# Attention score operands repacked: both head groups share one 102-row contraction, with zero-padded K stacks and a full-height value product

A Trainium2 kernel in raw Bass, reviewed for correctness before it was run.

## The reference

~~~python
import numpy as np
import jax
import jax.numpy as jnp
def _softmax(x, axis=-1):
    return jax.nn.softmax(x, axis=axis)
def _gelu(x):
    return jax.nn.gelu(x, approximate=True)
def _silu(x):
    return jax.nn.silu(x)
def _sigmoid(x):
    return jax.nn.sigmoid(x)
def _layernorm(x, axis=-1, eps=1e-05):
    m = jnp.mean(x, axis=axis, keepdims=True)
    v = jnp.var(x, axis=axis, keepdims=True)
    return (x - m) / jnp.sqrt(v + eps)
def _scatter_add(tgt, idx, src, axis=0):
    return tgt.at[idx].add(src)
def _segment_sum(src, seg, n):
    return jax.ops.segment_sum(src, seg, n)
kernel_name = 'mk_decoder_preln_d1_seqx_r8_217c9c'
def setup_inputs(seed: int=0):
    np.random.seed(seed)
    _w = jnp.asarray
    def _rec_inputs():
        import jax
        import jax.numpy as jnp
        _rk = jax.random.key(seed)
        x = -0.0002928 + 1 * jax.random.normal(jax.random.fold_in(_rk, 1), (64, 128, 128), jnp.float32)
        _lenS = 128 - jax.random.randint(jax.random.fold_in(_rk, 7), (64,), 0, max(1, 128 // 4) + 1, jnp.int32)
        _lenS2 = 77 - jax.random.randint(jax.random.fold_in(_rk, 8), (64,), 0, max(1, 77 // 4) + 1, jnp.int32)
        _ctx_1024P = jax.random.normal(jax.random.fold_in(_rk, 11), (64, 16, 128), jnp.float32)
        _ctx_1024c = jax.random.dirichlet(jax.random.fold_in(_rk, 511), 0.3 * jnp.ones((16,), jnp.float32), (64, 77))
        _ctx_1024t = jnp.einsum('bsk,bkd->bsd', _ctx_1024c, _ctx_1024P)
        _ctx_1024t = _ctx_1024t * jax.lax.rsqrt(jnp.mean(jnp.square(_ctx_1024t)) + 1e-12) * 0.953939
        ctx_1024 = -1.39393e-06 + 0.999914 * (_ctx_1024t + 0.3 * jax.random.normal(jax.random.fold_in(_rk, 611), (64, 77, 128), jnp.float32))
        _validS = jnp.arange(128)[None, :] < _lenS[:, None]
        _validS2 = jnp.arange(77)[None, :] < _lenS2[:, None]
        _causal = jnp.tril(jnp.ones((128, 128), dtype=bool))
        mask_BxSxS2_if1 = jnp.where(jnp.ones((64, 128, 77), dtype=bool), 1, 0).astype(jnp.int32)
        return (x, ctx_1024, mask_BxSxS2_if1)
    x, ctx_1024, mask_BxSxS2_if1 = _rec_inputs()
    def _L0_attn_setup():
        import jax, jax.numpy as jnp
        import numpy as np
        NUM_HEADS = 16
        key = jax.random.key(seed)
        ks = jax.random.split(key, 6)
        B, S, D = (2, 256, 128)
        x = jax.random.normal(ks[0], (B, S, D), dtype=jnp.float32)
        s = 1.0 / np.sqrt(D)
        Wq = jax.random.normal(ks[1], (D, D), dtype=jnp.float32) * s
        Wk = jax.random.normal(ks[2], (D, D), dtype=jnp.float32) * s
        Wv = jax.random.normal(ks[3], (D, D), dtype=jnp.float32) * s
        Wff = jax.random.normal(ks[4], (D, D), dtype=jnp.float32) * s
        bff = jax.random.normal(ks[5], (D,), dtype=jnp.float32) * 0.01
        return {'x': x, 'Wq': Wq, 'Wk': Wk, 'Wv': Wv, 'Wff': Wff, 'bff': bff}
    _L0_attn_all = _L0_attn_setup()
    _L0_attn_in = {k: v for k, v in _L0_attn_all.items() if k in ('Wq', 'Wk', 'Wv', 'Wff', 'bff')}
    del _L0_attn_all
    def _L0_xattn_setup():
        import jax, jax.numpy as jnp
        import numpy as np
        NUM_HEADS = 16
        D_MODEL = 128
        D_K = D_MODEL // NUM_HEADS
        def _split_heads(x):
            B, S, _ = x.shape
            return x.reshape(B, S, NUM_HEADS, D_K).transpose(0, 2, 1, 3)
        key = jax.random.key(seed)
        ks = jax.random.split(key, 12)
        B, S = (2, 256)
        scale = 1.0 / np.sqrt(D_MODEL)
        inp = {'query': jax.random.normal(ks[0], (B, S, D_MODEL), jnp.float32), 'key': jax.random.normal(ks[1], (B, S, D_MODEL), jnp.float32), 'value': jax.random.normal(ks[2], (B, S, D_MODEL), jnp.float32), 'mask': jnp.ones((B, S, S), jnp.int32), 'Wq': jax.random.normal(ks[3], (D_MODEL, D_MODEL), jnp.float32) * scale, 'bq': jax.random.normal(ks[4], (D_MODEL,), jnp.float32) * scale, 'Wk': jax.random.normal(ks[5], (D_MODEL, D_MODEL), jnp.float32) * scale, 'bk': jax.random.normal(ks[6], (D_MODEL,), jnp.float32) * scale, 'Wv': jax.random.normal(ks[7], (D_MODEL, D_MODEL), jnp.float32) * scale, 'bv': jax.random.normal(ks[8], (D_MODEL,), jnp.float32) * scale, 'Wo': jax.random.normal(ks[9], (D_MODEL, D_MODEL), jnp.float32) * scale, 'bo': jax.random.normal(ks[10], (D_MODEL,), jnp.float32) * scale}
        return inp
    _L0_xattn_all = _L0_xattn_setup()
    _L0_xattn_in = {k: v for k, v in _L0_xattn_all.items() if k in ('Wq', 'bq', 'Wk', 'bk', 'Wv', 'bv', 'Wo', 'bo')}
    del _L0_xattn_all
    def _L0_ffn_setup():
        import jax, jax.numpy as jnp
        import numpy as np
        EPS = 1e-12
        def _l2norm(v):
            n = jnp.sqrt(jnp.sum(v * v, axis=-1, keepdims=True))
            return v / jnp.maximum(n, EPS)
        key = jax.random.key(seed)
        ks = jax.random.split(key, 6)
        B, S, D, F, E = (2, 256, 128, 512, 8)
        std = 0.02
        return {'x': jax.random.normal(ks[0], (B, S, D), jnp.float32), 'Wp': jax.random.normal(ks[1], (D, D), jnp.float32) * (1.0 / np.sqrt(D)), 'sim_matrix': jax.random.normal(ks[2], (E, D), jnp.float32) * std, 'temperature': jnp.asarray(1.0, jnp.float32), 'W1': jax.random.normal(ks[3], (E, D, F), jnp.float32) * (1.0 / np.sqrt(D)), 'b1': jnp.zeros((E, F), jnp.float32), 'W2': jax.random.normal(ks[4], (E, F, D), jnp.float32) * (1.0 / np.sqrt(F)), 'b2': jnp.zeros((E, D), jnp.float32)}
    _L0_ffn_all = _L0_ffn_setup()
    _L0_ffn_in = {k: v for k, v in _L0_ffn_all.items() if k in ('Wp', 'sim_matrix', 'temperature', 'W1', 'b1', 'W2', 'b2')}
    del _L0_ffn_all
    return {'x': x, 'ctx_1024': ctx_1024, 'mask_BxSxS2_if1': mask_BxSxS2_if1, 'L0_attn_Wq': _L0_attn_in['Wq'], 'L0_attn_Wk': _L0_attn_in['Wk'], 'L0_attn_Wv': _L0_attn_in['Wv'], 'L0_attn_Wff': _L0_attn_in['Wff'], 'L0_attn_bff': _L0_attn_in['bff'], 'L0_xattn_Wq': _L0_xattn_in['Wq'], 'L0_xattn_bq': _L0_xattn_in['bq'], 'L0_xattn_Wk': _L0_xattn_in['Wk'], 'L0_xattn_bk': _L0_xattn_in['bk'], 'L0_xattn_Wv': _L0_xattn_in['Wv'], 'L0_xattn_bv': _L0_xattn_in['bv'], 'L0_xattn_Wo': _L0_xattn_in['Wo'], 'L0_xattn_bo': _L0_xattn_in['bo'], 'L0_ffn_Wp': _L0_ffn_in['Wp'], 'L0_ffn_sim_matrix': _L0_ffn_in['sim_matrix'], 'L0_ffn_temperature': _L0_ffn_in['temperature'], 'L0_ffn_W1': _L0_ffn_in['W1'], 'L0_ffn_b1': _L0_ffn_in['b1'], 'L0_ffn_W2': _L0_ffn_in['W2'], 'L0_ffn_b2': _L0_ffn_in['b2']}
def reference(x, ctx_1024, mask_BxSxS2_if1, L0_attn_Wq, L0_attn_Wk, L0_attn_Wv, L0_attn_Wff, L0_attn_bff, L0_xattn_Wq, L0_xattn_bq, L0_xattn_Wk, L0_xattn_bk, L0_xattn_Wv, L0_xattn_bv, L0_xattn_Wo, L0_xattn_bo, L0_ffn_Wp, L0_ffn_sim_matrix, L0_ffn_temperature, L0_ffn_W1, L0_ffn_b1, L0_ffn_W2, L0_ffn_b2):
    import jax
    import jax.numpy as jnp
    def _L0_attn_ref(x, Wq, Wk, Wv, Wff, bff):
        import jax, jax.numpy as jnp
        import numpy as np
        NUM_HEADS = 16
        B, S, D = x.shape
        H = NUM_HEADS
        Dh = D // H
        q = x @ Wq.T * (1.0 / jnp.sqrt(jnp.asarray(D, x.dtype)))
        k = x @ Wk.T
        v = x @ Wv.T
        q = q.reshape(B, S, H, Dh)
        k = k.reshape(B, S, H, Dh)
        v = v.reshape(B, S, H, Dh)
        scores = jnp.einsum('bqhd,bkhd->bhqk', q, k)
        attn = jax.nn.softmax(scores, axis=-1)
        out = jnp.einsum('bhqk,bkhd->bqhd', attn, v).reshape(B, S, D)
        return out @ Wff.T + bff
    def _L0_xattn_ref(query, key, value, mask, Wq, bq, Wk, bk, Wv, bv, Wo, bo):
        import jax, jax.numpy as jnp
        import numpy as np
        NUM_HEADS = 16
        D_MODEL = 128
        D_K = D_MODEL // NUM_HEADS
        def _split_heads(x):
            B, S, _ = x.shape
            return x.reshape(B, S, NUM_HEADS, D_K).transpose(0, 2, 1, 3)
        q = _split_heads(query @ Wq.T + bq)
        k = _split_heads(key @ Wk.T + bk)
        v = _split_heads(value @ Wv.T + bv)
        scores = jnp.einsum('bhqd,bhkd->bhqk', q, k) / np.sqrt(D_K)
        scores = jnp.where(mask[:, None, :, :] == 0, jnp.float32(-1000000000.0), scores)
        p_attn = jax.nn.softmax(scores, axis=-1)
        attn = jnp.einsum('bhqk,bhkd->bhqd', p_attn, v)
        B, _, S, _ = attn.shape
        x = attn.transpose(0, 2, 1, 3).reshape(B, S, D_MODEL)
        return x @ Wo.T + bo
    def _L0_ffn_ref(x, Wp, sim_matrix, temperature, W1, b1, W2, b2):
        import jax, jax.numpy as jnp
        import numpy as np
        EPS = 1e-12
        def _l2norm(v):
            n = jnp.sqrt(jnp.sum(v * v, axis=-1, keepdims=True))
            return v / jnp.maximum(n, EPS)
        E = sim_matrix.shape[0]
        top_k = 2
        proj = jnp.einsum('bsd,ed->bse', x, Wp)
        pn = _l2norm(proj)
        sn = _l2norm(sim_matrix)
        gate_scores = jnp.einsum('bsd,ed->bse', pn, sn) / temperature
        top_v, top_i = jax.lax.top_k(gate_scores, top_k)
        gate_probs = jax.nn.softmax(top_v, axis=-1)
        comb = jnp.sum(jax.nn.one_hot(top_i, E, dtype=x.dtype) * gate_probs[..., None], axis=-2)
        h = jax.nn.gelu(jnp.einsum('bsd,edf->ebsf', x, W1) + b1[:, None, None, :], approximate=False)
        eo = jnp.einsum('ebsf,efd->ebsd', h, W2) + b2[:, None, None, :]
        out = jnp.einsum('ebsd,bse->bsd', eo, comb)
        return out
    x = x + _L0_attn_ref(_layernorm(x, axis=-1), L0_attn_Wq, L0_attn_Wk, L0_attn_Wv, L0_attn_Wff, L0_attn_bff)
    x = x + _L0_xattn_ref(_layernorm(x, axis=-1), ctx_1024, ctx_1024, mask_BxSxS2_if1, L0_xattn_Wq, L0_xattn_bq, L0_xattn_Wk, L0_xattn_bk, L0_xattn_Wv, L0_xattn_bv, L0_xattn_Wo, L0_xattn_bo)
    x = x + _L0_ffn_ref(_layernorm(x, axis=-1), L0_ffn_Wp, L0_ffn_sim_matrix, L0_ffn_temperature, L0_ffn_W1, L0_ffn_b1, L0_ffn_W2, L0_ffn_b2)
    return x
_drawn_inputs = setup_inputs
def setup_inputs(seed=0):
    import zlib
    import numpy as np
    out = dict(_drawn_inputs(seed))
    spreads = {'L0_ffn_b1': (0.0, 0.1), 'L0_ffn_b2': (0.0, 0.1)}
    factors = {}
    for name, (base, spread) in spreads.items():
        noise = np.random.default_rng([zlib.crc32(name.encode()), seed]).standard_normal(out[name].shape)
        drawn = base * np.exp(spread * noise) if base else spread * noise
        out[name] = jnp.asarray(drawn.astype(out[name].dtype))
    for name, factor in factors.items():
        out[name] = (out[name] * factor).astype(out[name].dtype)
    return out
~~~

## The kernel before

This version passed the check below.

Parts that the change does not touch are left out, as marked.

~~~python
import concourse.bass as bass
from concourse import mybir
from contextlib import ExitStack
F32 = mybir.dt.float32
F32R = mybir.dt.float32r
BF16 = mybir.dt.bfloat16
I32 = mybir.dt.int32
U32 = mybir.dt.uint32
ALU = mybir.AluOpType
ACT = mybir.ActivationFunctionType
AX = mybir.AxisListType
B, S, D = 64, 128, 128
SC = 77
H, DH = 16, 8
E, F = 8, 512
NS = 4
NB = B // NS
T = NS * S
TC = NS * SC
FC = F // 128
NPAIR = 6
KS = NPAIR * DH
KM = KS + 3
HG = H // 2
MASKED = -(2.0 ** 100)
LN_EPS = 1e-5
L2_EPS2 = 1e-24
UNITS = 4 * NS
LEAD = 2
BANK = {"q": 0, "k": 1, "cq": 0, "ck": 0, "m": 1, "cm": 0}
VW = 32
class Steps:
    def __init__(self, sem, per):
        self.sem, self.per = sem, per
    def val(self, block, k=None):
        return block * self.per + (self.per if k is None else k)
def program(nc, x, ctx_in, mask, Wq, Wk, Wv, Wff, bff, xWq, xbq, xWk, xbk, xWv, xbv, xWo, xbo,
            Wp, WpT, sim, temp, W1, b1, W2, b2, out):
    ctx = ExitStack()
    with ctx:
        def sb(name, shape, dt=F32):
            return ctx.enter_context(nc.sbuf_tensor(name, shape, dt))
        def pb(name, shape):
            return ctx.enter_context(nc.psum_tensor(name, shape, F32))
        def sem(name, per=1):
            return Steps(ctx.enter_context(nc.semaphore(name)), per)
        def dram(name, shape, dt=F32):
            return nc.dram_tensor(name, shape, dt, kind="Internal").ap()
# ... lines 49 to 51 left out
        out_v = out.rearrange("(n s) p d -> n p s d", s=NS)
        stk = {"q": dram("stk_q", [NPAIR, D, T], BF16), "k": dram("stk_k", [NPAIR, D, T], BF16),
               "cq": dram("stk_cq", [NPAIR, D, T], BF16), "ck": dram("stk_ck", [NPAIR, D, TC], BF16)}
        mscr = {"m": dram("mscr", [3, H, T], BF16), "cm": dram("cmscr", [3, H, T], BF16)}
        x3_d = dram("x3_d", [NB, 128, NS, D])
        xt_d = dram("xt_d", [NB, 128, T])
# ... lines 58 to 64 left out
        bff_b, bo_b = sb("bff_b", [128, D]), sb("bo_b", [128, D])
        bv_b = sb("bv_b", [SC, D])
        bq_c, bk_c = sb("bq_c", [128, 1]), sb("bk_c", [128, 1])
        wp_n = sb("wp_n", [128, 128])
# ... lines 69 to 77 left out
        def sa(name, shape, dt=F32):
            return phase_a.enter_context(nc.sbuf_tensor(name, shape, dt))
        xin, xagain = sa("xin", [128, NS, D]), sa("xagain", [128, NS, D])
        cin = sa("cin", [SC, NS, D])
        mk = sa("mk", [128, NS, SC], I32)
        mbias = sa("mbias", [128, NS, SC], BF16)
        xres, x2, x2res, x3 = (sa(n, [128, NS, D]) for n in ("xres", "x2", "x2res", "x3"))
        xn = {n: sa(f"xn_{n}", [128, NS, D]) for n in ("1", "2", "3")}
        xnT = {n: sa(f"xnT_{n}", [128, T]) for n in ("1", "2", "3")}
        cT = sa("cT", [128, TC])
        lnst = {n: sa(f"lnst_{n}", [128, NS, 6]) for n in ("1", "2", "3")}
        lnmv = {n: sa(f"lnmv_{n}", [128, NS, 2]) for n in ("1", "2", "3")}
        lnve = {n: sa(f"lnve_{n}", [128, NS]) for n in ("1", "2", "3")}
        lnrs = {n: sa(f"lnrs_{n}", [128, NS]) for n in ("1", "2", "3")}
        parts = {n: sa(f"parts_{n}", [128, 3, T], BF16) for n in ("q", "k", "cq")}
        parts["ck"] = sa("parts_ck", [128, 3, TC], BF16)
        parts["m"] = sa("parts_m", [H, 3, T], BF16)
        parts["cm"] = sa("parts_cm", [H, 3, T], BF16)
        rest = {n: sa(f"rest_{n}", [128, T]) for n in ("q", "k", "cq")}
        rest["ck"] = sa("rest_ck", [128, TC])
        rest["m"] = sa("rest_m", [H, T])
        rest["cm"] = sa("rest_cm", [H, T])
        qs, ks, cqs = (sa(n, [128, HG, T], BF16) for n in ("qs", "ks", "cqs"))
        cks = sa("cks", [128, HG, TC], BF16)
        vaug = sa("vaug", [128, NS, H, VW])
        cvaug = sa("cvaug", [SC, NS, H, VW])
        negm = {n: sa(f"negm_{n}", [128, NS, 2, HG]) for n in ("m", "cm")}
        probs = [sa(f"probs{i}", [128, T]) for i in range(2)]
        oT = {n: sa(f"oT_{n}", [128, NS, T]) for n in ("s", "c")}
        rden = {n: sa(f"rden_{n}", [128, NS, H]) for n in ("s", "c")}
        on = {n: sa(f"on_{n}", [128, NS, H, DH]) for n in ("s", "c")}
        onT = {n: sa(f"onT_{n}", [128, T]) for n in ("s", "c")}
        sq_junk = sa("sq_junk", [128, NS, D])
        ss, ssc, rn = sa("ss", [128, NS]), sa("ssc", [128, NS]), sa("rn", [128, NS])
        graw, gs = sa("graw", [128, NS, E]), sa("gs", [128, NS, E])
        top_v = sa("top_v", [128, NS, 8])
        top_i = sa("top_i", [128, NS, 8], U32)
        top_f = sa("top_f", [128, NS, 2])
        dv, ev, den, p1, p2 = (sa(n, [128, NS]) for n in ("dv", "ev", "den", "p1", "p2"))
        eq1, eq2, c1, c2, comb = (sa(n, [128, NS, E]) for n in ("eq1", "eq2", "c1", "c2", "comb"))
        combT = sa("combT", [E, T])
        sc_m = [pb(f"sc_m{i}", [128, 512]) for i in range(2)]
        sc_a = [pb(f"sc_a{i}", [128, 512]) for i in range(2)]
        pv = [pb(f"pv{i}", [128, 512]) for i in range(2)]
        wb = [pb(f"wb{i}", [128, 512]) for i in range(2)]
        const_in = sem("const_in")
        ident_ok, ones_ok, vones_ok = sem("ident_ok"), sem("ones_ok"), sem("vones_ok")
        sim_sq, sim_pow, sim_ok, simT_f, simT_ok, wps_f, wps_ok, itemp_ok = (
            sem(n) for n in ("sim_sq", "sim_pow", "sim_ok", "simT_f", "simT_ok", "wps_f", "wps_ok", "itemp_ok"))
# ... lines 127 to 131 left out
        ln_ve = {n: sem(f"ln{n}_ve") for n in "123"}
        ln_rs = {n: sem(f"ln{n}_rs") for n in "123"}
        ln_ok = {n: sem(f"ln{n}_ok") for n in "123"}
        ONE = ("x1T", "x2T", "x3T", "cT", "q", "k", "v", "cq", "ck", "cv", "m", "cm", "onT_s", "onT_c",
               "y_s", "y_c", "pj0", "pj1", "combT")
        filled = {n: sem(f"{n}_filled") for n in ONE}
        drained = {n: sem(f"{n}_drained") for n in ONE}
        for n in ("s", "c"):
            filled[f"oTT_{n}"] = sem(f"oTT_{n}_filled", NS)
            drained[f"oTT_{n}"] = sem(f"oTT_{n}_drained", NS)
        part1 = {n: sem(f"{n}_part1") for n in ("q", "k", "cq", "ck", "m", "cm")}
        part2 = {n: sem(f"{n}_part2") for n in part1}
        part3 = {n: sem(f"{n}_part3") for n in part1}
        dumped = {n: sem(f"{n}_dumped", 48) for n in ("q", "k", "cq", "ck")}
        dumped["m"], dumped["cm"] = sem("m_dumped", 16), sem("cm_dumped", 16)
        stacked = {n: sem(f"{n}_stacked", 32) for n in part1}
        max_f = {n: sem(f"{n}_sc_filled", UNITS) for n in ("m", "cm")}
        max_ok = {n: sem(f"{n}_max_ok", UNITS) for n in ("m", "cm")}
        st_f = {n: sem(f"st_{n}_filled", UNITS) for n in ("s", "c")}
        exp_ok = {n: sem(f"exp_{n}_ok", UNITS) for n in ("s", "c")}
        pv_ok = {n: sem(f"pv_{n}_ok", UNITS) for n in ("s", "c")}
        oT_ok = {n: sem(f"oT_{n}_ok", NS) for n in ("s", "c")}
        rden_ok = {n: sem(f"rden_{n}_ok", NS) for n in ("s", "c")}
        ss_ok = sem("ss_ok", 2)
        ssc_ok, rn_ok, gs_ok, dv_ok, ev_ok, comb_ok = (
            sem(n) for n in ("ssc_ok", "rn_ok", "gs_ok", "dv_ok", "ev_ok", "comb_ok"))
        gate_step = sem("gate_step", 8)
        x3_st, xt_st, comb_st = sem("x3_st", 16), sem("xt_st", 16), sem("comb_st", 16)
        CONSTS = [(w_q, Wq), (w_k, Wk), (w_v, Wv), (w_ff, Wff), (cw_q, xWq), (cw_k, xWk), (cw_v, xWv), (cw_o, xWo),
                  (bff_b, bff.unsqueeze(0).broadcast_to([128, D])), (bo_b, xbo.unsqueeze(0).broadcast_to([128, D])),
                  (bv_b, xbv.unsqueeze(0).broadcast_to([SC, D])),
                  (bq_c, xbq.unsqueeze(1)), (bk_c, xbk.unsqueeze(1)), (wp_n, Wp), (wpx[:, 0:D], WpT), (sim_n, sim),
                  (temp_b, temp.unsqueeze(0).broadcast_to([128, 1])),
# ... lines 165 to 169 left out
                body(t)
            with engine.Fori(2, NB - 2) as t:
                body(t)
            for t in range(NB - 2, NB + 2):
                body(t)
        def wait_block(engine, s, b, k=None):
            if on_(b):
                engine.wait_ge(s.sem, s.val(b, k))
        with nc.Block() as block:
            @block.sync
            def _(sp):
                for dst, src in CONSTS:
                    sp.dma_start(dst[:, :, :] if len(dst.shape) == 3 else dst[:, :], src).then_inc(const_in.sem, 16)
                sp.dma_start(cin[:], ctx_v[0]).then_inc(c_in.sem, 16)
                sp.dma_start(mk[:], mask_v[0]).then_inc(mk_in.sem, 16)
                sp.wait_ge(ones_ok.sem, 4)
                def dump(n, b):
                    sp.wait_ge(part3[n].sem, part3[n].val(b))
                    scr, p = stk[n], parts[n]
                    cols = p.shape[2]
                    if n in ("q", "cq"):
                        runs = [(0, 3, p[:, 0:1, :].broadcast_to([128, 3, cols])),
                                (3, 5, p[:, 1:2, :].broadcast_to([128, 2, cols])), (5, 6, p[:, 2:3, :])]
                    else:
                        runs = [(0, 3, p[:, 0:3, :]), (3, 5, p[:, 0:2, :]), (5, 6, p[:, 0:1, :])]
                    for lo, hi, src in runs:
                        sp.dma_start(scr[lo:hi].rearrange("c r t -> r c t"), src).then_inc(dumped[n].sem, 16)
                def stack(n, b, dst):
                    sp.wait_ge(dumped[n].sem, dumped[n].val(b))
                    view = stk[n].rearrange("c (i g j) t -> g (c i) j t", i=DH, g=2)
                    for g in range(2):
                        sp.dma_start(dst[64 * g:64 * g + KS, :, :], view[g]).then_inc(stacked[n].sem, 16)
                def fold(n, b, dst):
                    sp.wait_ge(part3[n].sem, part3[n].val(b))
                    sp.dma_start(mscr[n].rearrange("c h t -> h c t"), parts[n][:]).then_inc(dumped[n].sem, 16)
                    sp.wait_ge(dumped[n].sem, dumped[n].val(b))
                    view = mscr[n].rearrange("c (g j) t -> g c j t", g=2)
                    for g in range(2):
                        sp.dma_start(dst[64 * g + KS:64 * g + KM, :, :], view[g]).then_inc(stacked[n].sem, 16)
                def body(t):
                    if on_(t + 2):
                        wait_block(sp, ln_ok["1"], t + 1)
                        sp.dma_start(xin[:], x_v[t + 2]).then_inc(x_in.sem, 16)
                    if on_(t + 1):
                        wait_block(sp, xres_ok, t)
                        sp.dma_start(xagain[:], x_v[t + 1]).then_inc(xa_in.sem, 16)
                        for n, dst in (("q", qs), ("k", ks)):
                            wait_block(sp, st_f["s"], t)
                            stack(n, t + 1, dst)
                    if on_(t - 1):
                        fold("cm", t - 1, cqs)
                    if on_(t - 2):
                        sp.wait_ge(drained["x3T"].sem, drained["x3T"].val(t - 2))
                        sp.dma_start(xt_d[t - 2], xnT["3"][:]).then_inc(xt_st.sem, 16)
                    if on_(t):
# ... lines 225 to 227 left out
                        dump("ck", t)
                        dump("cq", t)
                    if on_(t):
                        for n, dst in (("cq", cqs), ("ck", cks)):
                            wait_block(sp, st_f["c"], t - 1)
                            stack(n, t, dst)
                    if on_(t + 1):
                        fold("m", t + 1, qs)
                    if on_(t) and on_(t + 1):
                        sp.wait_ge(mb_ok.sem, mb_ok.val(t))
# ... lines 238 to 251 left out
            def _(pool):
# ... lines 253 to 261 left out
                def power(n, b):
                    pool.wait_ge(ln_ve[n].sem, ln_ve[n].val(b))
                    nc.gpsimd.tensor_tensor(out=lnrs[n][:], in0=lnve[n][:], in1=mhalf[:], op=ALU.pow)\
                        .then_inc(ln_rs[n].sem, 1)
                def residual(dst, src, bias, done):
                    nc.gpsimd.tensor_tensor(out=dst[:], in0=src[:], in1=bias[:].unsqueeze(1).broadcast_to([128, NS, D]),
                                            op=ALU.add).then_inc(done.sem, 1)
# ... lines 269 to 308 left out
            def _(act):
                act.wait_ge(const_in.sem, 16 * len(CONSTS))
                def evac(dst, n, b, bank, cols=T, rows=128):
                    act.wait_ge(filled[n].sem, filled[n].val(b))
                    nc.scalar.activation(dst, wb[bank][0:rows, 0:cols], ACT.Copy).then_inc(drained[n].sem, 1)
                def first(n, b, bias=None):
                    p = parts[n]
# ... lines 316 to 319 left out
                    else:
                        i = nc.scalar.activation(p[:, 0, :], src, ACT.Identity, bias=bias[:, 0:1])
                    i.then_inc(part1[n].sem, 1)
                def attend(n, b, rows, scale):
                    for u in range(UNITS):
                        act.wait_ge(st_f[n].sem, st_f[n].val(b, u + 1))
# ... lines 326 to 335 left out
                act.wait_ge(simT_f.sem, 1)
                nc.scalar.activation(simT[:], wb[0][:, 0:E], ACT.Copy).then_inc(simT_ok.sem, 1)
                act.wait_ge(wps_f.sem, 1)
                nc.scalar.activation(wpx[:, D:D + E], wb[0][:, 0:E], ACT.Copy).then_inc(wps_ok.sem, 1)
                def body(t):
                    if on_(t):
# ... lines 342 to 346 left out
                    if on_(t + 1):
                        act.wait_ge(filled["v"].sem, filled["v"].val(t + 1))
                        nc.scalar.activation(vaug[:, :, :, 0:DH], wb[0][:].rearrange("p (s h i) -> p s h i", s=NS, h=H),
                                             ACT.Copy).then_inc(drained["v"].sem, 1)
                    if on_(t - 2):
                        if on_(t - 3):
                            act.wait_ge(xt_st.sem, xt_st.val(t - 3))
                        evac(xnT["3"][:], "x3T", t - 2, 1)
                        for half in range(2):
                            n = f"pj{half}"
                            act.wait_ge(filled[n].sem, filled[n].val(t - 2))
                            for k in range(2):
                                s, a = 2 * half + k, (D + E) * k
                                i = nc.scalar.activation(sq_junk[:, s, :], wb[half][:, a:a + D], ACT.Square,
                                                         accum_out=ss[:, s:s + 1])
                            i.then_inc(ss_ok.sem, 1)
                            raw = wb[half][:, 0:2 * (D + E)].rearrange("p (k c) -> p k c", k=2)[:, :, D:D + E]
                            nc.scalar.activation(graw[:, 2 * half:2 * half + 2, :], raw, ACT.Copy)\
                                .then_inc(drained[n].sem, 1)
                    if on_(t):
                        evac(cT[:], "cT", t, 1, TC)
                        first("ck", t, bk_c)
                        evac(xnT["2"][:], "x2T", t, 1)
                        first("cq", t, bq_c)
                    if on_(t - 1):
                        attend("c", t - 1, SC, float(DH) ** -0.5)
                    if on_(t - 2):
                        act.wait_ge(dv_ok.sem, dv_ok.val(t - 2))
                        nc.scalar.activation(ev[:], dv[:], ACT.Exp).then_inc(ev_ok.sem, 1)
                    if on_(t + 1):
                        first("m", t + 1)
                    if on_(t - 1):
                        evac(onT["c"][:], "onT_c", t - 1, 0)
                    if on_(t - 2):
                        if on_(t - 3):
                            act.wait_ge(comb_st.sem, comb_st.val(t - 3))
                        evac(combT[:], "combT", t - 2, 0, T, E)
                    if on_(t + 2):
                        evac(xnT["1"][:], "x1T", t + 2, 1)
                        first("q", t + 2)
                        first("k", t + 2)
                steps(act, body)
            @block.vector
            def _(dve):
                for tile in (qs, ks, cqs, cks):
                    nc.vector.memset(tile[:], 1.0).then_inc(ones_ok.sem, 1)
                for tile in (vaug, cvaug):
                    nc.vector.memset(tile[:], 0.0).then_inc(vones_ok.sem, 1)
                dve.wait_ge(vones_ok.sem, 2)
                for tile in (vaug, cvaug):
                    nc.vector.memset(tile[:, :, :, DH:DH + 1], 1.0).then_inc(vones_ok.sem, 1)
                for e in range(E):
                    i = nc.vector.memset(iota8[:, e:e + 1], float(e))
                i.then_inc(itemp_ok.sem, 1)
                dve.wait_ge(const_in.sem, 16 * len(CONSTS))
                nc.vector.reciprocal(itemp[:], temp_b[:]).then_inc(itemp_ok.sem, 1)
                dve.wait_ge(itemp_ok.sem, 2)
                def stats(n, b, src):
                    for s in range(NS):
                        i = nc.vector.bn_stats(lnst[n][:, s, :], src[:, s, :])
                    i.then_inc(ln_st[n].sem, 1)
                    dve.wait_ge(ln_st[n].sem, ln_st[n].val(b, 1))
                    dve.nop(nofuse=True)
                    for s in range(NS):
                        i = nc.vector.bn_aggr(lnmv[n][:, s, :], lnst[n][:, s, :])
                    i.then_inc(ln_st[n].sem, 1)
# ... lines 413 to 420 left out
                def second(n, b, bias=None):
                    p, r = parts[n], rest[n]
                    dve.wait_ge(part1[n].sem, part1[n].val(b))
                    src = wb[BANK[n]][0:p.shape[0], 0:p.shape[2]]
                    if bias is None:
                        i = nc.vector.tensor_tensor(out=r[:], in0=src, in1=p[:, 0, :], op=ALU.subtract)
                    else:
                        i = nc.vector.scalar_tensor_tensor(out=r[:], in0=src, scalar=bias[:, 0:1], in1=p[:, 0, :],
                                                           op0=ALU.add, op1=ALU.subtract)
                    i.then_inc(drained[n].sem, 1)
                    dve.wait_ge(drained[n].sem, drained[n].val(b))
                    nc.vector.tensor_copy(p[:, 1, :], r[:]).then_inc(part2[n].sem, 1)
                def maxima(n, b, cols):
                    for u in range(UNITS):
                        s, half, g = u // 4, u // 2 % 2, u % 2
                        dve.wait_ge(max_f[n].sem, max_f[n].val(b, u + 1))
                        nc.vector.tensor_reduce(out=negm[n][:, s, g, 4 * half:4 * half + 4],
                                                in_=sc_m[u % 2][:, 0:4 * cols].rearrange("p (j k) -> p j k", j=4),
                                                op=ALU.max, axis=AX.X, negate=True).then_inc(max_ok[n].sem, 1)
                def finish(n, b, res, dst):
                    for s in range(NS):
                        k = f"oTT_{n}"
                        dve.wait_ge(filled[k].sem, filled[k].val(b, s + 1))
                        v = wb[s % 2][:].rearrange("p (h w) -> p h w", w=VW)
                        nc.vector.reciprocal(rden[n][:, s, :], v[:, :, DH]).then_inc(rden_ok[n].sem, 1)
                        dve.wait_ge(rden_ok[n].sem, rden_ok[n].val(b, s + 1))
                        nc.vector.tensor_tensor(out=on[n][:, s], in0=v[:, :, 0:DH],
                                                in1=rden[n][:, s, :].unsqueeze(2).broadcast_to([128, H, DH]),
                                                op=ALU.mult).then_inc(drained[k].sem, 1)
# ... lines 450 to 501 left out
                def body(t):
                    if on_(t - 1):
                        maxima("cm", t - 1, SC)
                    if on_(t - 2):
                        dve.wait_ge(drained["y_c"].sem, drained["y_c"].val(t - 2))
# ... lines 507 to 509 left out
                    if on_(t - 2):
                        normalise("3", t - 2, x3)
                    if on_(t):
                        wait_block(dve, x2res_ok, t - 1)
                        finish("s", t, xres, x2)
                        dve.wait_ge(drained["y_s"].sem, drained["y_s"].val(t))
                        stats("2", t, x2)
                    if on_(t - 2):
                        dve.wait_ge(ss_ok.sem, ss_ok.val(t - 2))
                        nc.vector.tensor_scalar(ssc[:], ss[:], L2_EPS2, None, ALU.max).then_inc(ssc_ok.sem, 1)
                    if on_(t):
                        normalise("2", t, x2)
                    if on_(t - 1):
                        dve.wait_ge(filled["cv"].sem, filled["cv"].val(t - 1))
                        nc.vector.tensor_tensor(
                            out=cvaug[:, :, :, 0:DH], in0=wb[0][0:SC, :].rearrange("p (s h i) -> p s h i", s=NS, h=H),
                            in1=bv_b[:].rearrange("p (h i) -> p h i", h=H).unsqueeze(1).broadcast_to([SC, NS, H, DH]),
                            op=ALU.add).then_inc(drained["cv"].sem, 1)
                    if on_(t):
                        second("ck", t, bk_c)
                        second("cq", t, bq_c)
                    if on_(t + 2):
                        dve.wait_ge(x_in.sem, x_in.val(t + 2))
                        stats("1", t + 2, xin)
                    if on_(t - 2):
                        choose(t - 2)
                    if on_(t + 2):
                        normalise("1", t + 2, xin)
                    if on_(t + 1):
                        maxima("m", t + 1, S)
                        second("m", t + 1)
# ... lines 541 to 550 left out
            def _(pe):
# ... lines 552 to 554 left out
                def claim(bank, n, b, k=None):
# ... lines 556 to 558 left out
                    user[bank] = (n, drained[n].val(b, k))
                def transposes(n, b, bank, pieces, rows):
                    claim(bank, n, b)
                    for j, src in enumerate(pieces):
                        w = src.shape[0]
                        i = nc.tensor.transpose(wb[bank][0:rows, j * w:(j + 1) * w], src, ident[0:w, 0:w])
                    i.then_inc(filled[n].sem, 1)
                def product(n, b, lhsT, rhs, cols):
                    claim(BANK[n], n, b)
                    nc.tensor.matmul(wb[BANK[n]][:, 0:cols], lhsT, rhs, start=True, stop=True).then_inc(filled[n].sem, 1)
                def by_token(n, b, bank, lhs, w, width, rows):
                    claim(bank, n, b)
                    for s in range(NS):
                        i = nc.tensor.matmul(wb[bank][0:rows, s * width:(s + 1) * width], lhs[:, s * rows:(s + 1) * rows],
                                             w, start=True, stop=True)
                    i.then_inc(filled[n].sem, 1)
                def scores(n, b, u, qst, kst, cols, masked):
                    s, half, g = u // 4, u // 2 % 2, u % 2
                    if u >= 2:
                        pe.wait_ge(max_ok[n].sem, max_ok[n].val(b, u - 1))
                    r = slice(64 * g, 64 * g + KS)
                    for j in range(4):
                        i = nc.tensor.matmul(sc_m[u % 2][:, j * cols:(j + 1) * cols],
                                             qst[r, 4 * half + j, s * S:(s + 1) * S],
                                             kst[r, 4 * half + j, s * cols:(s + 1) * cols],
                                             start=(j == 0 or not masked), stop=not masked, skip_group_check=masked)
                    if masked:
                        i = nc.tensor.matmul(sc_m[u % 2][:, 0:4 * cols], identb[:],
                                             mbias[:, s, :].unsqueeze(1).broadcast_to([128, 4, cols]),
                                             start=False, stop=True, skip_group_check=True)
                    i.then_inc(max_f[n].sem, 1)
                def shifted(n, b, u, qst, kst, cols, masked):
                    s, half, g = u // 4, u // 2 % 2, u % 2
                    if u >= 2:
                        pe.wait_ge(exp_ok[n].sem, exp_ok[n].val(b, u - 1))
                    r = slice(64 * g, 64 * g + KM)
                    for j in range(4):
                        i = nc.tensor.matmul(sc_a[u % 2][0:cols, j * S:(j + 1) * S],
                                             kst[r, 4 * half + j, s * cols:(s + 1) * cols],
                                             qst[r, 4 * half + j, s * S:(s + 1) * S],
                                             start=(j == 0 or not masked), stop=not masked, skip_group_check=masked)
                    if masked:
                        i = nc.tensor.matmul(sc_a[u % 2][0:cols, :], mbias[:, s, :],
                                             identb[:].unsqueeze(1).broadcast_to([128, 4, S]),
                                             start=False, stop=True, skip_group_check=True)
                    i.then_inc(st_f[n].sem, 1)
                def values(n, b, u, va, cols):
                    s, half, g = u // 4, u // 2 % 2, u % 2
                    pe.wait_ge(exp_ok[n].sem, exp_ok[n].val(b, u + 1))
                    if s >= 2 and u % 4 == 0:
                        pe.wait_ge(oT_ok[n].sem, oT_ok[n].val(b, s - 1))
                    for c in range(4):
                        i = nc.tensor.matmul(pv[s % 2][32 * c:32 * c + VW, (u % 4) * S:(u % 4 + 1) * S],
                                             va[:, s, HG * g + 4 * half + c, :],
                                             probs[u % 2][0:cols, c * S:(c + 1) * S], start=True, stop=True)
                    i.then_inc(pv_ok[n].sem, 1)
                def beside(attn, maxi):
                    for u in range(UNITS + LEAD + 1):
                        if maxi and u < UNITS:
                            scores(maxi[0], maxi[1], u, *maxi[2:])
                        if attn:
                            n, b, qst, kst, va, cols, masked = attn
                            if LEAD <= u < UNITS + LEAD:
                                shifted(n, b, u - LEAD, qst, kst, cols, masked)
                            if u > LEAD:
                                values(n, b, u - LEAD - 1, va, cols)
                def maxima_T(n, b):
                    pe.wait_ge(max_ok[n].sem, max_ok[n].val(b))
                    transposes(n, b, BANK[n], [negm[n][:, s].rearrange("p g j -> p (g j)") for s in range(NS)], H)
                def output(n, b, w):
                    for s in range(NS):
                        k = f"oTT_{n}"
                        claim(s % 2, k, b, s + 1)
                        pe.wait_ge(oT_ok[n].sem, oT_ok[n].val(b, s + 1))
                        for slot in range(4):
                            i = nc.tensor.transpose(wb[s % 2][:, slot * S:(slot + 1) * S],
                                                    oT[n][:, s, slot * S:(slot + 1) * S], ident[:])
                        i.then_inc(filled[k].sem, 1)
                    pe.wait_ge(drained[f"oTT_{n}"].sem, drained[f"oTT_{n}"].val(b))
                    transposes(f"onT_{n}", b, 0, [on[n][:, s].rearrange("p h i -> p (h i)") for s in range(NS)], 128)
                    pe.wait_ge(drained[f"onT_{n}"].sem, drained[f"onT_{n}"].val(b))
                    by_token(f"y_{n}", b, 1, onT[n], w[:], D, S)
                pe.wait_ge(sim_ok.sem, 1)
                nc.tensor.transpose(wb[0][:, 0:E], sim_u[:], ident[0:E, 0:E]).then_inc(simT_f.sem, 1)
                pe.wait_ge(simT_ok.sem, 1)
                nc.tensor.matmul(wb[0][:, 0:E], wp_n[:], simT[:], start=True, stop=True).then_inc(wps_f.sem, 1)
                pe.wait_ge(wps_ok.sem, 1)
                pe.wait_ge(vones_ok.sem, 4)
                def body(t):
                    if not isinstance(t, int) or 2 < t <= NB - 2:
                        user[0], user[1] = ("q", drained["q"].val(t + 1)), ("k", drained["k"].val(t + 1))
                    attn = maxi = None
                    if on_(t):
                        pe.wait_ge(drained["v"].sem, drained["v"].val(t))
                        pe.wait_ge(stacked["m"].sem, stacked["m"].val(t))
                        attn = ("s", t, qs, ks, vaug, S, False)
                    if on_(t - 1):
                        for n in ("cq", "ck"):
                            pe.wait_ge(stacked[n].sem, stacked[n].val(t - 1))
                        pe.wait_ge(mb_ok.sem, mb_ok.val(t - 1))
                        maxi = ("cm", t - 1, cqs, cks, SC, True)
                    beside(attn, maxi)
                    if on_(t - 1):
# ... lines 662 to 666 left out
                    if on_(t - 2):
                        pe.wait_ge(ln_ok["3"].sem, ln_ok["3"].val(t - 2))
                        transposes("x3T", t - 2, 1, [xn["3"][:, s, :] for s in range(NS)], 128)
                        pe.wait_ge(drained["x3T"].sem, drained["x3T"].val(t - 2))
                        for half in range(2):
                            n = f"pj{half}"
                            claim(half, n, t - 2)
                            for k in range(2):
                                s = 2 * half + k
# ... lines 676 to 690 left out
                    if on_(t - 1):
                        pe.wait_ge(drained["cv"].sem, drained["cv"].val(t - 1))
                        pe.wait_ge(stacked["cm"].sem, stacked["cm"].val(t - 1))
                        attn = ("c", t - 1, cqs, cks, cvaug, SC, True)
                    if on_(t + 1):
                        for n in ("q", "k"):
                            pe.wait_ge(stacked[n].sem, stacked[n].val(t + 1))
                        maxi = ("m", t + 1, qs, ks, S, False)
                    beside(attn, maxi)
# ... lines 700 to 717 left out
def phase_b(nc, ctx, sb, sem, a):
    ident, b1_c, b2_r = a["ident"], a["b1_c"], a["b2_r"]
    h_banks, y_banks, z_bank, t_bank = a["h_banks"], a["y_banks"], a["z_bank"], a["t_bank"]
    NU = E * FC
    LAG = 2
    NG = 3
# ... lines 724 to 753 left out
    with nc.Block() as block:
# ... lines 755 to 784 left out
        def _(act):
# ... lines 786 to 788 left out
            def body(b, prev, nxt):
                for n in range(NU):
                    act.wait_ge(h_f.sem, h_f.val(b, n + 1))
                    if n >= NG:
                        act.wait_ge(gl_ok.sem, gl_ok.val(b, n - NG + 1))
                    elif prev:
                        act.wait_ge(gl_ok.sem, gl_ok.val(b - 1))
# ... lines 796 to 812 left out
        def _(dve):
# ... lines 814 to 836 left out
            def body(b, prev, nxt):
                for n in range(NU):
                    if n >= NG:
                        dve.wait_ge(w2_done.sem, w2_done.val(b, n - NG + 1))
                    elif prev:
                        dve.wait_ge(w2_done.sem, w2_done.val(b - 1))
                    dve.wait_ge(g_ok.sem, g_ok.val(b, n + 1))
                    nc.vector.tensor_copy(gh[n % NG][:], g[n % NG][:]).then_inc(gh_ok.sem, 1)
                    dve.wait_ge(gh_ok.sem, gh_ok.val(b, n + 1))
                    nc.vector.tensor_tensor(out=gl[n % NG][:], in0=g[n % NG][:], in1=hi32(gh[n % NG][:]), op=ALU.subtract)\
# ... lines 847 to 858 left out
        def _(pe):
            pe.wait_ge(wl_ok.sem, 2)
            def up(b, n):
# ... lines 862 to 869 left out
                nc.tensor.matmul(o, w1h[:, e, w], xl[:], start=False, stop=False)
                nc.tensor.matmul(o, w1l[:, e, w], xh[:], start=False, stop=True).then_inc(h_f.sem, 1)
            def down(b, n):
                e, c = n // FC, n % FC
# ... lines 874 to 891 left out
            def body(b, prev, nxt):
                pe.wait_ge(ct_in.sem, ct_in.val(b))
                if prev:
                    pe.wait_ge(acc_ok.sem, acc_ok.val(b - 1, 1))
                nc.tensor.matmul(z_bank[:], b2_r[:], ct[:], start=True, stop=True).then_inc(z_f.sem, 1)
                pe.wait_ge(xl_ok.sem, xl_ok.val(b))
                for n in range(NU + LAG):
# ... lines 899 to 906 left out
_OUT = ("out_dram", (B, S, D))
def kernel(x, ctx_1024, mask_BxSxS2_if1, L0_attn_Wq, L0_attn_Wk, L0_attn_Wv, L0_attn_Wff, L0_attn_bff, L0_xattn_Wq,
# ... lines 909 to 930 left out
    for name, value in arrays.items():
        value = np.ascontiguousarray(value)
        fed[f"{name}_dram"] = value
        args.append(nc.dram_tensor(f"{name}_dram", value.shape, mybir.dt.from_np(value.dtype), kind="ExternalInput").ap())
    out = nc.dram_tensor(_OUT[0], _OUT[1], F32, kind="ExternalOutput").ap()
# ... lines 936 to 939 left out
~~~

## The change

The split-bf16 score matmuls used two 64-partition halves, one per head group, with K of 48 or 51. The new layout interleaves both groups' Q rows in one 96-row stack plus six shift rows. Each head's K column block carries zeros in the other group's rows, so every score matmul runs from partition 0 with K of 96 or 102. `cvaug` grows to 128 rows with a zero tail, so the value product always contracts over 128 partitions, and Q needs only one stacking DMA.

~~~diff
--- before.py
+++ after.py
@@ -19,10 +19,12 @@
 TC = NS * SC
 FC = F // 128
 NPAIR = 6
 KS = NPAIR * DH
-KM = KS + 3
-HG = H // 2
+NG = 2
+HG = H // NG
+KR = NG * KS
+KM = KR + NG * 3
 MASKED = -(2.0 ** 100)
 LN_EPS = 1e-5
 L2_EPS2 = 1e-24
 UNITS = 4 * NS
@@ -96,12 +98,12 @@
         rest = {n: sa(f"rest_{n}", [128, T]) for n in ("q", "k", "cq")}
         rest["ck"] = sa("rest_ck", [128, TC])
         rest["m"] = sa("rest_m", [H, T])
         rest["cm"] = sa("rest_cm", [H, T])
-        qs, ks, cqs = (sa(n, [128, HG, T], BF16) for n in ("qs", "ks", "cqs"))
-        cks = sa("cks", [128, HG, TC], BF16)
+        qs, cqs = sa("qs", [KM, HG, T], BF16), sa("cqs", [KM, HG, T], BF16)
+        ks, cks = sa("ks", [KM, H, T], BF16), sa("cks", [KM, H, TC], BF16)
         vaug = sa("vaug", [128, NS, H, VW])
-        cvaug = sa("cvaug", [SC, NS, H, VW])
+        cvaug = sa("cvaug", [128, NS, H, VW])
         negm = {n: sa(f"negm_{n}", [128, NS, 2, HG]) for n in ("m", "cm")}
         probs = [sa(f"probs{i}", [128, T]) for i in range(2)]
         oT = {n: sa(f"oT_{n}", [128, NS, T]) for n in ("s", "c")}
         rden = {n: sa(f"rden_{n}", [128, NS, H]) for n in ("s", "c")}
@@ -143,9 +145,9 @@
         part2 = {n: sem(f"{n}_part2") for n in part1}
         part3 = {n: sem(f"{n}_part3") for n in part1}
         dumped = {n: sem(f"{n}_dumped", 48) for n in ("q", "k", "cq", "ck")}
         dumped["m"], dumped["cm"] = sem("m_dumped", 16), sem("cm_dumped", 16)
-        stacked = {n: sem(f"{n}_stacked", 32) for n in part1}
+        stacked = {n: sem(f"{n}_stacked", 16 if n in ("q", "cq") else 32) for n in part1}
         max_f = {n: sem(f"{n}_sc_filled", UNITS) for n in ("m", "cm")}
         max_ok = {n: sem(f"{n}_max_ok", UNITS) for n in ("m", "cm")}
         st_f = {n: sem(f"st_{n}_filled", UNITS) for n in ("s", "c")}
         exp_ok = {n: sem(f"exp_{n}_ok", UNITS) for n in ("s", "c")}
@@ -181,9 +183,9 @@
                 for dst, src in CONSTS:
                     sp.dma_start(dst[:, :, :] if len(dst.shape) == 3 else dst[:, :], src).then_inc(const_in.sem, 16)
                 sp.dma_start(cin[:], ctx_v[0]).then_inc(c_in.sem, 16)
                 sp.dma_start(mk[:], mask_v[0]).then_inc(mk_in.sem, 16)
-                sp.wait_ge(ones_ok.sem, 4)
+                sp.wait_ge(ones_ok.sem, 8)
                 def dump(n, b):
                     sp.wait_ge(part3[n].sem, part3[n].val(b))
                     scr, p = stk[n], parts[n]
                     cols = p.shape[2]
@@ -195,18 +197,22 @@
                     for lo, hi, src in runs:
                         sp.dma_start(scr[lo:hi].rearrange("c r t -> r c t"), src).then_inc(dumped[n].sem, 16)
                 def stack(n, b, dst):
                     sp.wait_ge(dumped[n].sem, dumped[n].val(b))
-                    view = stk[n].rearrange("c (i g j) t -> g (c i) j t", i=DH, g=2)
-                    for g in range(2):
-                        sp.dma_start(dst[64 * g:64 * g + KS, :, :], view[g]).then_inc(stacked[n].sem, 16)
+                    if n in ("q", "cq"):
+                        view = stk[n].rearrange("c (i g j) t -> (c i g) j t", i=DH, g=NG)
+                        sp.dma_start(dst[0:KR, :, :], view).then_inc(stacked[n].sem, 16)
+                    else:
+                        view = stk[n].rearrange("c (i g j) t -> g (c i) j t", i=DH, g=NG)
+                        for g in range(NG):
+                            sp.dma_start(dst[g:KR:NG, g * HG:(g + 1) * HG, :], view[g]).then_inc(stacked[n].sem, 16)
                 def fold(n, b, dst):
                     sp.wait_ge(part3[n].sem, part3[n].val(b))
                     sp.dma_start(mscr[n].rearrange("c h t -> h c t"), parts[n][:]).then_inc(dumped[n].sem, 16)
                     sp.wait_ge(dumped[n].sem, dumped[n].val(b))
-                    view = mscr[n].rearrange("c (g j) t -> g c j t", g=2)
-                    for g in range(2):
-                        sp.dma_start(dst[64 * g + KS:64 * g + KM, :, :], view[g]).then_inc(stacked[n].sem, 16)
+                    view = mscr[n].rearrange("c (g j) t -> g c j t", g=NG)
+                    for g in range(NG):
+                        sp.dma_start(dst[KR + 3 * g:KR + 3 * g + 3, :, :], view[g]).then_inc(stacked[n].sem, 16)
                 def body(t):
                     if on_(t + 2):
                         wait_block(sp, ln_ok["1"], t + 1)
                         sp.dma_start(xin[:], x_v[t + 2]).then_inc(x_in.sem, 16)
@@ -387,15 +393,22 @@
                         first("k", t + 2)
                 steps(act, body)
             @block.vector
             def _(dve):
-                for tile in (qs, ks, cqs, cks):
-                    nc.vector.memset(tile[:], 1.0).then_inc(ones_ok.sem, 1)
+                for tile in (ks, cks):
+                    nc.vector.memset(tile[:], 0.0).then_inc(ones_ok.sem, 1)
+                dve.wait_ge(ones_ok.sem, 2)
+                for tile in (ks, cks):
+                    nc.vector.memset(tile[KR:KR + 3, 0:HG, :], 1.0).then_inc(ones_ok.sem, 1)
+                    nc.vector.memset(tile[KR:KM, HG:H, :], 1.0).then_inc(ones_ok.sem, 1)
+                dve.wait_ge(ones_ok.sem, 6)
+                for tile in (ks, cks):
+                    nc.vector.memset(tile[KR:KR + 3, HG:H, :], 0.0).then_inc(ones_ok.sem, 1)
                 for tile in (vaug, cvaug):
                     nc.vector.memset(tile[:], 0.0).then_inc(vones_ok.sem, 1)
                 dve.wait_ge(vones_ok.sem, 2)
-                for tile in (vaug, cvaug):
-                    nc.vector.memset(tile[:, :, :, DH:DH + 1], 1.0).then_inc(vones_ok.sem, 1)
+                for tile, rows in ((vaug, 128), (cvaug, SC)):
+                    nc.vector.memset(tile[0:rows, :, :, DH:DH + 1], 1.0).then_inc(vones_ok.sem, 1)
                 for e in range(E):
                     i = nc.vector.memset(iota8[:, e:e + 1], float(e))
                 i.then_inc(itemp_ok.sem, 1)
                 dve.wait_ge(const_in.sem, 16 * len(CONSTS))
@@ -521,9 +534,9 @@
                         normalise("2", t, x2)
                     if on_(t - 1):
                         dve.wait_ge(filled["cv"].sem, filled["cv"].val(t - 1))
                         nc.vector.tensor_tensor(
-                            out=cvaug[:, :, :, 0:DH], in0=wb[0][0:SC, :].rearrange("p (s h i) -> p s h i", s=NS, h=H),
+                            out=cvaug[0:SC, :, :, 0:DH], in0=wb[0][0:SC, :].rearrange("p (s h i) -> p s h i", s=NS, h=H),
                             in1=bv_b[:].rearrange("p (h i) -> p h i", h=H).unsqueeze(1).broadcast_to([SC, NS, H, DH]),
                             op=ALU.add).then_inc(drained["cv"].sem, 1)
                     if on_(t):
                         second("ck", t, bk_c)
@@ -575,13 +588,12 @@
                 def scores(n, b, u, qst, kst, cols, masked):
                     s, half, g = u // 4, u // 2 % 2, u % 2
                     if u >= 2:
                         pe.wait_ge(max_ok[n].sem, max_ok[n].val(b, u - 1))
-                    r = slice(64 * g, 64 * g + KS)
                     for j in range(4):
                         i = nc.tensor.matmul(sc_m[u % 2][:, j * cols:(j + 1) * cols],
-                                             qst[r, 4 * half + j, s * S:(s + 1) * S],
-                                             kst[r, 4 * half + j, s * cols:(s + 1) * cols],
+                                             qst[0:KR, 4 * half + j, s * S:(s + 1) * S],
+                                             kst[0:KR, HG * g + 4 * half + j, s * cols:(s + 1) * cols],
                                              start=(j == 0 or not masked), stop=not masked, skip_group_check=masked)
                     if masked:
                         i = nc.tensor.matmul(sc_m[u % 2][:, 0:4 * cols], identb[:],
                                              mbias[:, s, :].unsqueeze(1).broadcast_to([128, 4, cols]),
@@ -590,28 +602,27 @@
                 def shifted(n, b, u, qst, kst, cols, masked):
                     s, half, g = u // 4, u // 2 % 2, u % 2
                     if u >= 2:
                         pe.wait_ge(exp_ok[n].sem, exp_ok[n].val(b, u - 1))
-                    r = slice(64 * g, 64 * g + KM)
                     for j in range(4):
                         i = nc.tensor.matmul(sc_a[u % 2][0:cols, j * S:(j + 1) * S],
-                                             kst[r, 4 * half + j, s * cols:(s + 1) * cols],
-                                             qst[r, 4 * half + j, s * S:(s + 1) * S],
+                                             kst[:, HG * g + 4 * half + j, s * cols:(s + 1) * cols],
+                                             qst[:, 4 * half + j, s * S:(s + 1) * S],
                                              start=(j == 0 or not masked), stop=not masked, skip_group_check=masked)
                     if masked:
                         i = nc.tensor.matmul(sc_a[u % 2][0:cols, :], mbias[:, s, :],
                                              identb[:].unsqueeze(1).broadcast_to([128, 4, S]),
                                              start=False, stop=True, skip_group_check=True)
                     i.then_inc(st_f[n].sem, 1)
-                def values(n, b, u, va, cols):
+                def values(n, b, u, va):
                     s, half, g = u // 4, u // 2 % 2, u % 2
                     pe.wait_ge(exp_ok[n].sem, exp_ok[n].val(b, u + 1))
                     if s >= 2 and u % 4 == 0:
                         pe.wait_ge(oT_ok[n].sem, oT_ok[n].val(b, s - 1))
                     for c in range(4):
                         i = nc.tensor.matmul(pv[s % 2][32 * c:32 * c + VW, (u % 4) * S:(u % 4 + 1) * S],
                                              va[:, s, HG * g + 4 * half + c, :],
-                                             probs[u % 2][0:cols, c * S:(c + 1) * S], start=True, stop=True)
+                                             probs[u % 2][:, c * S:(c + 1) * S], start=True, stop=True)
                     i.then_inc(pv_ok[n].sem, 1)
                 def beside(attn, maxi):
                     for u in range(UNITS + LEAD + 1):
                         if maxi and u < UNITS:
@@ -620,9 +631,9 @@
                             n, b, qst, kst, va, cols, masked = attn
                             if LEAD <= u < UNITS + LEAD:
                                 shifted(n, b, u - LEAD, qst, kst, cols, masked)
                             if u > LEAD:
-                                values(n, b, u - LEAD - 1, va, cols)
+                                values(n, b, u - LEAD - 1, va)
                 def maxima_T(n, b):
                     pe.wait_ge(max_ok[n].sem, max_ok[n].val(b))
                     transposes(n, b, BANK[n], [negm[n][:, s].rearrange("p g j -> p (g j)") for s in range(NS)], H)
                 def output(n, b, w):
~~~

## The check

The check is the build for the chip, then a run in the instruction-level simulator with its race detector on. The run must end, and the outputs must be finite and agree with the reference within bounds. The ways it can end:

A. it passes
B. a data race: two accesses to the same memory (SBUF, PSUM or DRAM) that nothing orders, a PSUM bank conflict among them
C. a semaphore race: a wait that different increments can meet, or an increment or clear that is not ordered with a wait and can change what the wait sees
D. deadlock or hang: instructions wait on each other for ever, whether the build finds the cycle, the simulator stops, or the run times out
E. NaN or inf turns up in an output or on the way
F. wrong values: finite, but they differ from the reference by more than the check allows
G. a read of memory that was never written or still holds another tile's data, or an access out of bounds
H. the build refuses the kernel: no space, an operand or instruction that the hardware rules do not allow, or a check of the builder such as low-precision accumulation
I. the chip stops the program with an error

## The review, before the run

**Row order of Q against K.** `stk` has D split as `(i g j)` with strides 16T, 8T and T. Because 128T = 8·16T and 16T = 2·8T, `(c i g)` merges into one dimension, and Q row = 16c + 2i + g. K is written to `dst[g:KR:NG, g * HG:(g + 1) * HG, :]`. Its n-th row is 2(8c+i)+g, which is the same number, and 1:96:2 gives 48 rows, matching `view[g]`. For a head of group g the other 48 rows keep the initial zero, since no DMA writes that combination. The dot product is unchanged.

**Shift rows.** `fold` fills Q rows 96..98 with group 0 and 99..101 with group 1. In K the final state is:
- Heads 0..7: 96..98 are one (second memset) and 99..101 are zero (first memset).
- Heads 8..15: 96..101 become one, then 96..98 return to zero.

Each head gets exactly its own three parts. Every compute write starts at partition 0 or 96.

**Memset order and counts.** `ones_ok` receives 2 + 4 + 2 = 8. DVE waits for 2 before the ones and for 6 before re-zeroing, so no overlapping pair is unordered. SP waits for 8 before any stack. PE reads `ks` and `cks` only after `stacked`, which SP's DMAs raise, so PE inherits the order.

**Uninitialised reads.** `qs` and `cqs` are no longer memset, but 96 + 6 = 102 rows are the whole tile. `scores` reads only `0:KR` after `stacked` of q or cq. `shifted` reads all rows after `stacked` of m or cm as well.

**`stacked` arithmetic.** q and cq issue one DMA of 16. k, ck, m and cm issue two, so 32. The visible waits use `val()`, so they follow the new step.

**Reuse in flight.**
- `stack` for q/k at t+1 waits for all of `st_f["s"]` at t; cq/ck at t wait for `st_f["c"]` at t-1. PE issues the matching `scores` before those increments.
- Folds follow the same SP waits and need the new block's maxima.
- DRAM scratch is rewritten only after projections or, for `mscr`, maxima transposes that PE issues behind its `stacked` waits.

**Stale `probs` rows.** Cross attention writes rows 0..76, while `values` now reads 128. Rows 77..127 hold self-attention exponentials. `attend("s", 0)` runs at t = 0, and the first cross values run at t = 1, so both buffers are written by then. The shift by the row maximum keeps them finite. `cvaug` rows 77..127 are zero: the full memset clears them, and the ones and V writes stop at `SC`. The stale part adds exactly zero, with no NaN. PE already waited on `exp_ok["s"]` for those units. The write-after-read pairs are the same instructions as before, whose rows already overlapped.

**`cvaug` start-up.** Zeros, a wait for 2, then ones; PE waits for `vones_ok` 4. The V write uses `cvaug[0:SC, ...]`, matching its 77-row inputs.

**PSUM.** Destinations, start/stop flags and bank rotation are unchanged. K, the operand start partition and the K stack's head index differ.

**Space.** `ks` grows by 8192 bytes per partition and `cks` by 4928. Visible phase-A buffers total about 153 KB. Even with roughly 10 KB of constants that is well below the usable 208 KiB given by the Trainium skill's "SBUF — State Buffer".

**Names.** `NG = 2` is module level; `phase_b` binds its own `NG = 3`, so its ring depth is unaffected.

**Numerics.** The same six bf16 pair products accumulate in fp32, with exact zeros added.

**Least trusted place.** The K stack's destination steps two partitions per row. The skill's "DMA: Bandwidth & Descriptors" says a DMA takes its partition from dim 0 and objects only to later dims that step partitions. Here the step is in dim 0, and compute operands still step one row. The remaining doubt is whether the builder accepts a stepped partition slice.

A 0.86, B 0.02, C 0.01, D 0.01, E 0.01, F 0.03, G 0.02, H 0.04, I 0.00

Forecast: A.

## The result

The version passed the check.

## Which parts matter

Each of these was run through the same check:

- the change without its part at lines 147 to 185 (from `stacked = {n: sem(f"{n}_stacked", 32) for n in part1}`) of the kernel before: deadlocked ("DeadlockException: Deadlock detected! / simulate(): machine quiescent with 30 timeline(s) still parked — deadlock: /   core 0 I-1497: parked on SemWait { wait: SyncWait { sync_type: semaphore, id: 204, ant_name: Some("m_sc_filled"), wait_mode: sem_ge_imm, wait_value: Some(1), wait_reg: None }, receive_overhead_ns: 7 }")
- the change without its part at lines 199 to 392 (from `view = stk[n].rearrange("c (i g j) t -> g (c i) j t", i=DH, g=2)`) of the kernel before: was refused by the build ("IndexError: slice (Some(64), Some(112), None) for dimension 0 is out of range [0, 102] for [102, 8, 512] /   line 250, in _: steps(sp, body) /   line 172, in steps: body(t)")
- the change without its part at lines 396 to 525 (from `for tile in (vaug, cvaug):`) of the kernel before: was refused by the build ("AssertionError: tensor_tensor partition size mismatch: AP[0] has 128 partitions, AP[1] has 77 partitions /   line 395, in program: @block.vector /   line 562, in _: steps(dve, body)")

## Why

The key claim is that interleaving both head groups leaves each dot product the same. `stack` places Q by `"c (i g j) t -> (c i g) j t"`, so a Q row is 16c + 2i + g. K goes to `dst[g:KR:NG, g * HG:(g + 1) * HG, :]`; its n-th row is 2n + g with n = 8c + i, the same row. For a head of group g, the 48 rows of the other group keep the initial zero, because no K DMA writes that pair of rows and head columns. Swapping the stride for two contiguous halves on one side only would pair unlike rows and give wrong values (not run).

The six shift rows need K ones only in the head's own three. Three rounds of memset do this: zero everything, then ones, then `tile[KR:KR + 3, HG:H, :]` back to zero. `dve.wait_ge(ones_ok.sem, 2)` and `dve.wait_ge(ones_ok.sem, 6)` separate the rounds, and SP waits for all 8. Without the last round, and with SP's wait lowered to 6, heads 8 to 15 would add both groups' shifts (not run).

The semaphore step of `stacked` is decided by a run. Q now has one stacking DMA of 16, so its step must be 16. With the old 32 kept, the program deadlocked, with a timeline parked on `m_sc_filled` at value 1. UNITS is 16, so `val(0, 1)` is 1: the first unit of block 0, awaited by DVE in `maxima("m", ...)`.

In code order:
- PE's `pe.wait_ge(stacked[n].sem, stacked[n].val(t + 1))` stands before the `beside` call whose `scores` raise `m_sc_filled`.
- SP's `fold("m", t + 1, qs)` stands after the stack of Q for block 0 and before the next trip's stack of Q.

PE wants 0·32 + 32 = 32 and has 16. The next 16 lies behind SP's fold, which waits for `part3["m"]`. That needs the maxima, and DVE waits for PE's scores to compute them. The message names only DVE's link; the rest is read from the code. The same part also held the `ones_ok` wait of 8, whose effect alone was not run.

The operand heights are tied to the new tile. With the old `stack`, `fold` and memsets, the build refused `dst[64:112]` on a [102, 8, 512] tile: 64 + KS is 112.

`values` now contracts over 128 rows of `probs`, though cross attention works on SC = 77 keys. Rows 77 to 127 of `cvaug` must therefore be zero and those rows of `probs` must be finite. The full memset of `cvaug`, the ones written only to `tile[0:rows, ...]` with rows = SC, and the V write to `cvaug[0:SC, ...]` give the zeros. PE runs the self-attention units of a trip before the cross units, so the stale rows of `probs` are earlier exponentials; the lines that write them are left out above. Leaving out this part was refused by the build at the V write, 128 partitions against 77. The other half of the slip, ones in the tail rows, would put stale exponentials into the denominator and give finite wrong values; it was not run alone.

The runs do not show the value error of a wrong row order. They also do not measure whether the change is faster.

## On a chip

The K stack writes SBUF with a DMA whose partition dimension steps by two. The skill page on DMA says that the DMA takes the partition from dim 0 and warns against later dims that step partitions, but reports no measurement of a stepped dim 0, so on a chip this rests on the simulator alone. The other changed SBUF operands step one row and start at partition 0 or 96, except the second DMA of each `fold`, which starts at 99; nothing shown says that this version ran on a chip or how fast it would be.

## The review in hindsight

The forecast of A was right. The deciding step was to work out both row maps with numbers, Q at 16c + 2i + g and K at 2(8c + i) + g, and to list the final K shift rows for each half of the heads. That closed the main route to wrong values.

The count "q and cq issue one DMA of 16 ... k, ck, m and cm issue two, so 32" was the other load-bearing line; the run with the old step deadlocked. The check that the V write "matching its 77-row inputs" uses `cvaug[0:SC, ...]` is the place where a run with that part left out was refused by the build.

It named the stepped partition slice as least trusted, and the build accepted it. The stale `probs` rows were closed properly, by zero rows in `cvaug` and finite leftovers, rather than by assuming that unused rows do not matter. No real flaw stands out.

## What to carry to other kernels

When a change alters how many DMAs feed a semaphore, recompute the per-block step and every wait that uses it: one DMA of 16 behind a step of 32 deadlocked here. When a stack is interleaved, write the row number of both matmul operands as a formula and compare them. When a contraction is padded to full height, check that one operand's padding is zero and the other's is written and finite, and cut every write into the grown tile, other than the one that zeroes the padding, to the real rows.
